# A change to a kernel

A Trainium2 kernel in Tile. Each change is traced through the code before it is run; then its result is given, and at the end why.

## The inputs

From the reference program:

~~~python
kernel_name = 'mk_seq_preln_d1_jaxref_r8_56d71a'
_drawn_inputs = setup_inputs
def setup_inputs(seed: int=0):
    np.random.seed(seed)
    _w = jnp.asarray
    def _L0_attn_setup():
        import math
        import jax, jax.numpy as jnp
        import numpy as np
        B, T, H = (2, 256, 128)
        NH, WINDOW = (16, 32)
        HD = H // NH
        key = jax.random.key(seed)
        ks = jax.random.split(key, 4)
        x = jax.random.normal(ks[0], (B, T, H), dtype=jnp.float32)
        W_qkv = jax.random.normal(ks[1], (H, 3 * H), dtype=jnp.float32) * (1.0 / math.sqrt(H))
        b_qkv = jnp.zeros((3 * H,), dtype=jnp.float32)
        W_out = jax.random.normal(ks[2], (H, H), dtype=jnp.float32) * (1.0 / math.sqrt(H))
        b_out = jnp.zeros((H,), dtype=jnp.float32)
        return {'x': x, 'W_qkv': W_qkv, 'b_qkv': b_qkv, 'W_out': W_out, 'b_out': b_out}
    _L0_attn_in = _L0_attn_setup()
    def _L0_ffn_setup():
        import jax, jax.numpy as jnp
        import numpy as np
        DIM = 128
        HID = 512
        E = 8
        TOPK = 2
        ALPHA = 2.0
        B, T = (1, 256)
        DOWN_SCALE = 0.01
        key = jax.random.key(seed)
        ks = jax.random.split(key, 8)
        s = 1.0 / np.sqrt(DIM)
        sh = 1.0 / np.sqrt(HID)
        return {'x': jax.random.normal(ks[0], (B, T, DIM), jnp.float32), 'w_router': jax.random.uniform(ks[1], (DIM, E), jnp.float32, -s, s), 'w_up': jax.random.uniform(ks[2], (E - 1, DIM, HID), jnp.float32, -s, s), 'w_gate': jax.random.uniform(ks[3], (E - 1, DIM, HID), jnp.float32, -s, s), 'w_down': jax.random.normal(ks[4], (E - 1, HID, DIM), jnp.float32) * DOWN_SCALE, 'ws_up': jax.random.uniform(ks[5], (DIM, HID), jnp.float32, -s, s), 'ws_gate': jax.random.uniform(ks[6], (DIM, HID), jnp.float32, -s, s), 'ws_down': jax.random.normal(ks[7], (HID, DIM), jnp.float32) * DOWN_SCALE}
    _L0_ffn_in = _L0_ffn_setup()
    _d = {'L0_attn_x': _L0_attn_in['x'], 'L0_attn_W_qkv': _L0_attn_in['W_qkv'], 'L0_attn_b_qkv': _L0_attn_in['b_qkv'], 'L0_attn_W_out': _L0_attn_in['W_out'], 'L0_attn_b_out': _L0_attn_in['b_out'], 'L0_ffn_w_router': _L0_ffn_in['w_router'], 'L0_ffn_w_up': _L0_ffn_in['w_up'], 'L0_ffn_w_gate': _L0_ffn_in['w_gate'], 'L0_ffn_w_down': _L0_ffn_in['w_down'], 'L0_ffn_ws_up': _L0_ffn_in['ws_up'], 'L0_ffn_ws_gate': _L0_ffn_in['ws_gate'], 'L0_ffn_ws_down': _L0_ffn_in['ws_down']}
    _x0 = _d['L0_attn_x']
    _d['L0_attn_x'] = jax.random.normal(jax.random.fold_in(jax.random.key(seed), 1), (8, 512, 128), dtype=_x0.dtype)
    del _x0
    return _d
def setup_inputs(seed=0):
    import zlib
    import numpy as np
    out = dict(_drawn_inputs(seed))
    spreads = {'L0_attn_b_qkv': (0.0, 0.1), 'L0_attn_b_out': (0.0, 0.1)}
    factors = {'L0_ffn_w_router': 3.015,
     'L0_ffn_w_up': 2.869,
     'L0_ffn_w_gate': 2.977,
     'L0_ffn_w_down': 2.875}
    for name, (base, spread) in spreads.items():
        noise = np.random.default_rng([zlib.crc32(name.encode()), seed]).standard_normal(out[name].shape)
        drawn = base * np.exp(spread * noise) if base else spread * noise
        out[name] = jnp.asarray(drawn.astype(out[name].dtype))
    for name, factor in factors.items():
        out[name] = (out[name] * factor).astype(out[name].dtype)
    return out
~~~

## The kernel

This version passes the check below.

~~~python
import math
from contextlib import ExitStack
import concourse.bass as bass
import concourse.tile as tile
from concourse import mybir
from concourse.bass import ds
from concourse.masks import make_identity
from concourse._compat import with_exitstack
F32 = mybir.dt.float32
F32R = mybir.dt.float32r
BF16 = mybir.dt.bfloat16
I32 = mybir.dt.int32
AF = mybir.ActivationFunctionType
ALU = mybir.AluOpType
AX = mybir.AxisListType
PSUM = bass.MemoryType.PSUM
DRAM = bass.MemoryType.DRAM
P = 128
NEG = -1.0e30
WARM = (10, 2, 4)
FILL = (0, 1, 1, 1, 1, 1, 1, 0, 2, 0, 1, 1, 0)
def attention(ctx, tc, ps, x, wpk_d, x2a, rows, x2nT, lg, ident, late_setup, filler, man):
    nc = tc.nc
    B, T, D = x.shape
    TH = 256
    HB = T // TH
    NT2 = TH // P
    NQ = TH // 32
    NH = B * HB
    NU = NH * 4
    KC = TH + 32
    SC = 1.0 / math.sqrt(8.0)
    with ExitStack() as c:
        w1 = c.enter_context(tc.tile_pool(name="a_w1", bufs=1))
        w2 = c.enter_context(tc.tile_pool(name="a_w2", bufs=2))
        w3 = c.enter_context(tc.tile_pool(name="a_w3", bufs=3))
        dp = c.enter_context(tc.tile_pool(name="a_dp", bufs=3, space=DRAM))
        dp1 = c.enter_context(tc.tile_pool(name="a_dp1", bufs=1, space=DRAM))
        st = {}
        nhalf = w1.tile([P, NT2], F32, name="nhalf")
        wpk = w1.tile([P, wpk_d.shape[1]], F32, name="wpk")
        wqkv, wout, bo, wr, bqk = (
            wpk[:, 0:384], wpk[:, 384:512], wpk[:, 512:640], wpk[:, 640:648], wpk[:, 648:651]
        )
        qb_t = [w1.tile([P, 2, 4, 4, TH], BF16, name=f"qbd{i}") for i in range(2)]
        kb_t = [w1.tile([P, 2, 4, KC], BF16, name=f"kb{i}") for i in range(2)]
        vs_t = [w1.tile([P, NT2, 288], F32, name=f"vs{i}") for i in range(2)]
        v2_t = [w1.tile([P, NQ * 144 + 56], F32, name=f"v2{i}") for i in range(2)]
        vd_t = [dp1.tile([T + 32, 288], F32, name=f"vd{i}") for i in range(3)]
        mk = w1.tile([P, 96], BF16, name="mk")
        def xslice(H):
            return x2a[:, NT2 * H : NT2 * H + NT2, :]
        def load_x(H):
            b, hf = divmod(H, HB)
            nc.sync.dma_start(xslice(H), x[b, TH * hf : TH * hf + TH].rearrange("(t p) d -> p t d", p=P))
        def ln_stats(src, H, tag, fast=False):
            st_ = w2.tile([P, NT2, 6], F32, tag=f"st{tag}", name=f"st{tag}_{H}")
            mv = w2.tile([P, NT2, 2], F32, tag=f"mv{tag}", name=f"mv{tag}_{H}")
            ve = w2.tile([P, NT2], F32, tag=f"ve{tag}", name=f"ve{tag}_{H}")
            rs = w2.tile([P, NT2], F32, tag=f"rs{tag}", name=f"rs{tag}_{H}")
            for t in range(NT2):
                nc.vector.bn_stats(st_[:, t, :], src[:, t])
            for t in range(NT2):
                nc.vector.bn_aggr(mv[:, t, :], st_[:, t, :])
            (nc.vector if fast else nc.gpsimd).tensor_scalar(ve, mv[:, :, 1], 1e-5, None, op0=ALU.add)
            nc.gpsimd.tensor_tensor(rs, ve, nhalf, op=ALU.pow)
            st["ln", tag, H] = mv, rs
        def ln_norm(src, dst, H, tag):
            mv, rs = st.pop(("ln", tag, H))
            for t in range(NT2):
                if t % 2 == 0 or H < 3:
                    nc.vector.tensor_scalar(
                        dst[:, t], src[:, t], mv[:, t, 0:1], rs[:, t : t + 1], op0=ALU.subtract, op1=ALU.mult
                    )
                    continue
                nm = w2.tile([P, 1], F32, tag=f"nm{tag}", name=f"nm{tag}_{H}")
                nc.vector.scalar_tensor_tensor(nm, mv[:, t, 0:1], -1.0, rs[:, t : t + 1], op0=ALU.mult, op1=ALU.mult)
                nc.scalar.activation(dst[:, t], src[:, t], AF.Identity, bias=nm, scale=rs[:, t : t + 1])
        def prep_n(H):
            xn = w2.tile([P, NT2, D], F32, tag="xn", name=f"xn{H}")
            ln_norm(xslice(H), xn, H, "a")
            st["xn", H] = xn
        def prep_b(H):
            xn = st.pop(("xn", H))
            pt = ps.tile([P, 512], F32, tag="m", bufs=2, name=f"pxT{H}")
            for t in range(NT2):
                nc.tensor.transpose(pt[:, P * t : P * t + P], xn[:, t], ident)
            xT = w2.tile([P, TH], F32, tag="xT", name=f"xT{H}")
            nc.scalar.copy(xT, pt[:, :TH])
            st["xT", H] = xT
            st["qk", H] = w2.tile([P, 2, 4, TH], BF16, tag="qk", name=f"qk{H}")
            st["d", H, 0] = dp.tile([2, P, 3, TH], BF16, tag="qd", name=f"qd{H}")
            if H % HB == 0:
                st["kd", H // HB] = dp.tile([2, P, 3, T], BF16, tag="kd", name=f"kd{H}")
            st["d", H, 1] = st["kd", H // HB][:, :, :, TH * (H % HB) : TH * (H % HB) + TH]
        def prep_c(H, w):
            pq = ps.tile([P, 512], F32, tag="m", bufs=2, name=f"pq{H}_{w}")[:, :TH]
            nc.tensor.matmul(pq, wqkv[:, P * w : P * w + P], st["xT", H], start=True, stop=True)
            p3 = st["qk", H][:, w]
            hi = p3[:, 2 * w]
            rm = w2.tile([P, TH], F32, tag="rm", name=f"rm{H}_{w}")
            ro = rm
            if w == 0:
                hi, ro, pq = (
                    hi.rearrange("p (q n) -> p n q", q=32),
                    rm.rearrange("p (q n) -> p n q", q=32),
                    pq.rearrange("p (n q) -> p n q", q=32),
                )
            nc.scalar.activation(hi, pq, AF.Identity, bias=bqk[:, w : w + 1])
            st["c", H, w] = (ro, pq, hi, rm)
        def prep_s(H, *ws, fast=False):
            r = []
            for w in ws:
                ro, pq, hi, rm = st.pop(("c", H, w))
                nc.vector.scalar_tensor_tensor(ro, pq, bqk[:, w : w + 1], hi, op0=ALU.add, op1=ALU.subtract)
                p3 = st["qk", H][:, w]
                h, h2, m, l = (p3[:, k] for k in ((0, 1, 2, 3), (2, 3, 1, 0))[w])
                (nc.scalar.copy if fast else nc.gpsimd.tensor_copy)(m, rm)
                r.append((rm, h, h2, m, l))
            for rm, h, h2, m, l in r:
                nc.vector.tensor_copy(h2, h)
            for rm, h, h2, m, l in r:
                (nc.vector if fast else nc.gpsimd).tensor_sub(l, rm, m)
        def write_qk(H, w):
            for k in (1, 0):
                o = k if w else 1 - k
                nc.sync.dma_start(st["d", H, w][k], st["qk", H][:, w, o : o + 3])
        def prep_d(H):
            xT = st.pop(("xT", H))
            pv = ps.tile([P, 512], F32, tag="m", bufs=2, name=f"pv{H}")
            for t in range(NT2):
                nc.tensor.matmul(
                    pv[:, P * t : P * t + P], xT[:, P * t : P * t + P], wqkv[:, 2 * P : 3 * P],
                    start=True, stop=True,
                )
            for g2 in range(2):
                nc.scalar.copy(
                    vs_t[H % 2].rearrange("p t (a gp b h e) -> p a b t gp h e", a=2, gp=2, b=2, e=9)[:, g2, g2][
                        :, :, :, :, 0:8
                    ],
                    pv[:, : P * NT2].rearrange("p (t gp b h e) -> p b t gp h e", t=NT2, gp=2, b=2, e=8)[:, g2],
                )
        def write_v(H):
            b, hf = divmod(H, HB)
            nc.sync.dma_start(
                vd_t[b % 3][32 + TH * hf : 32 + TH * hf + TH, :].rearrange("(t p) e -> p t e", p=P), vs_t[H % 2]
            )
        def load_k(H):
            b, hf = divmod(H, HB)
            src = st["kd", b].rearrange("c (g r) s t -> (r s) (c g) t", g=4)
            o = 0 if hf else 32
            nc.sync.dma_start(
                kb_t[H % 2][0:96].rearrange("p c g t -> p (c g) t")[:, :, o:KC],
                src[:, :, TH * hf + o - 32 : TH * hf + TH],
            )
        def load_q(H):
            qb = qb_t[H % 2]
            for h4 in range(4):
                nc.sync.dma_start(
                    qb[24 * h4 : 24 * h4 + 24].rearrange("p c g h t -> p (c g) h t")[:, :, h4, :],
                    st["d", H, 0].rearrange("c (g h d) s t -> h (d s) (c g) t", g=4, h=4)[h4],
                )
        def load_v(H):
            b, hf = divmod(H, HB)
            vd = vd_t[b % 3]
            for g2 in range(2):
                src = bass.AP(
                    tensor=vd.tensor,
                    offset=vd.offset + TH * hf * 288 + g2 * 144,
                    ap=[[288, 64], [32 * 288, NQ], [1, 144]],
                )
                nc.sync.dma_start(
                    v2_t[H % 2][64 * g2 : 64 * g2 + 64, : 144 * NQ].rearrange("p (n e) -> p n e", e=144), src
                )
        def scores(i):
            H, n = divmod(i, 4)
            qb, kb = qb_t[H % 2], kb_t[H % 2]
            psc = ps.tile([P, 2, 4, 64], F32, tag="s", bufs=2, name=f"ps{i}")
            for j in range(2):
                tq = 2 * n + j
                for g in range(4):
                    for cc in range(2):
                        r = P if cc == j else 96
                        nc.tensor.matmul(
                            psc[:, j, g, :],
                            qb[0:r, cc, g].rearrange("p h (q n) -> p n (h q)", q=32)[:, tq],
                            kb[0:r, cc, g, 32 * tq : 32 * tq + 64],
                            start=cc == 0, stop=cc == 1,
                        )
            st["ps", i] = psc
        def softmax_a(i):
            pss = st.pop(("ps", i)).rearrange("p j g c -> p (j g) c")
            mx = w3.tile([P, 8], F32, tag="mx", name=f"mx{i}")
            nc.vector.tensor_reduce(mx, pss, axis=AX.X, op=ALU.max)
            st["mx", i] = pss, mx
        def softmax_s(i):
            pss, mx = st.pop(("mx", i))
            sm = w3.tile([P, 8, 64], F32, tag="sm", name=f"sm{i}")
            nc.vector.tensor_tensor(sm, pss, mx.unsqueeze(2).broadcast_to([P, 8, 64]), op=ALU.subtract)
            st["sm", i] = sm
        def softmax_b(i):
            pe = w3.tile([P, 512], F32, tag="pe", name=f"pe{i}")
            nc.scalar.activation(pe, st.pop(("sm", i)).rearrange("p s c -> p (s c)"), AF.Exp, scale=SC)
            st["pe", i] = pe
        def transp(i):
            pe = st.pop(("pe", i))
            ptp = ps.tile([P, 512], F32, tag="t", bufs=2, name=f"pt{i}")
            for k in range(4):
                nc.tensor.transpose(ptp[:, P * k : P * k + P], pe[:, P * k : P * k + P], ident)
            st["ptp", i] = ptp
        def transp_b(i):
            pT = w3.tile([P, 512], F32, tag="pT", name=f"pT{i}")
            nc.scalar.copy(pT, st.pop(("ptp", i)))
            st["pT", i] = pT
        def attv(i):
            H, n = divmod(i, 4)
            pT = st.pop(("pT", i))
            v2 = v2_t[H % 2]
            pa = ps.tile([P, 2, 2, P], F32, tag="v", bufs=1, name=f"pa{i}")
            for j in range(2):
                for gp in range(2):
                    k = 2 * j + gp
                    nc.tensor.matmul(
                        pa[:, j, gp],
                        pT[:, P * k : P * k + P],
                        v2[:, 144 * (2 * n + j) + 72 * gp : 144 * (2 * n + j) + 72 * gp + P],
                        start=True, stop=True,
                    )
            st["pa", i] = pa
        def attv_b(i):
            pa = st.pop(("pa", i))
            if i % 2 == 0:
                st["av", i // 2] = w3.tile([P, 2, 8, 9], F32, tag="av", name=f"av{i}")
            av = st["av", i // 2]
            for h4 in range(4):
                nc.scalar.copy(
                    av[32 * h4 : 32 * h4 + 32, i % 2].rearrange("p (a b) e -> p a b e", b=2),
                    pa[32 * h4 : 32 * h4 + 32, :, :, :72].rearrange("p j a (b h e) -> p (j a) b h e", b=2, e=9)[
                        :, :, :, h4
                    ],
                )
        def post_a(k):
            avs = st["av", k].rearrange("p u s e -> p (u s) e")
            rc = w3.tile([P, 16], F32, tag="rc", name=f"rc{k}")
            nc.vector.reciprocal(rc, avs[:, :, 8])
            ob = w3.tile([P, 128], F32, tag="ob", name=f"ob{k}")
            nc.gpsimd.tensor_tensor(
                ob.rearrange("p (s e) -> p s e", e=8), avs[:, :, 0:8],
                rc.unsqueeze(2).broadcast_to([P, 16, 8]), op=ALU.mult,
            )
            st["ob", k] = ob
        def post_b(k):
            oT = w3.tile([P, 128], F32, tag="oT", name=f"oT{k}")
            nc.vector.transpose(oT, st.pop(("ob", k)))
            st["oT", k] = oT
        def post_c(k):
            po = ps.tile([P, 512], F32, tag="o", bufs=1, name=f"po{k}")
            nc.tensor.matmul(po[:, :D], st.pop(("oT", k)), wout, start=True, stop=True)
            st["po", k] = po
        def post_d(k):
            nc.vector.tensor_add(x2a[:, k], x2a[:, k], st.pop(("po", k))[:, :D])
        def add_bo(H):
            nc.gpsimd.tensor_add(xslice(H), xslice(H), bo.unsqueeze(1).broadcast_to([P, NT2, D]))
        def rsl(H):
            return rows[:, NT2 * H : NT2 * H + NT2, 0:D]
        def router(H):
            pt = ps.tile([P, 512], F32, tag="o", bufs=1, name=f"pyT{H}")
            for t in range(NT2):
                nc.tensor.transpose(pt[:, P * t : P * t + P], rsl(H)[:, t], ident)
            nc.scalar.copy(x2nT[:, TH * H : TH * H + TH], pt[:, :TH])
        def router_b(H):
            pl = ps.tile([P, 512], F32, tag="o", bufs=1, name=f"pl{H}")
            for t in range(NT2):
                k = NT2 * H + t
                nc.tensor.matmul(pl[:, 8 * t : 8 * t + 8], x2nT[:, P * k : P * k + P], wr, start=True, stop=True)
            nc.scalar.copy(
                lg[:, NT2 * H : NT2 * H + NT2, :], pl[:, : 8 * NT2].rearrange("p (t e) -> p t e", e=8)
            )
        def setup_k(i):
            k = kb_t[i]
            for cc in range(2):
                m = k[96:128, cc]
                nc.vector.tensor_copy(
                    m[:, :, :TH].rearrange("p g (n q) -> p g n q", q=64),
                    mk[96:128, 32 * cc : 32 * cc + 64].unsqueeze(1).unsqueeze(1).broadcast_to([32, 4, TH // 64, 64]),
                )
                nc.vector.tensor_copy(
                    m[:, :, TH:KC], mk[96:128, 32 * cc : 32 * cc + 32].unsqueeze(1).broadcast_to([32, 4, 32])
                )
            if i == 0:
                nc.vector.memset(k[0:96].rearrange("p c g t -> p (c g) t")[:, :, 0:32], 0.0)
                nc.vector.memset(k[96:128, 0, :, 0:32], NEG)
        def zero_q(i, cc):
            nc.gpsimd.memset(qb_t[i][0:96, cc].bitcast(F32), 0.0)
        def ones_v(i):
            for g2 in range(2):
                nc.gpsimd.memset(
                    vs_t[i].rearrange("p t (a gp b h e) -> p a b t gp h e", a=2, gp=2, b=2, e=9)[:, g2, g2][
                        :, :, :, :, 8:9
                    ],
                    1.0,
                )
        man1 = ExitStack()
        man1.enter_context(tc.manual_schedule())
        load_x(0)
        nc.sync.dma_start(wpk, wpk_d)
        load_x(1)
        nc.vector.memset(nhalf, -0.5)
        mkf = w1.tile([P, 64], F32, name="mkf")
        nc.vector.memset(mkf[96:128], 0.0)
        nc.vector.memset(vs_t[0], 0.0)
        pw = ps.tile([P, 512], F32, tag="s", bufs=2, name="warm")
        def warm(n):
            for k in range(n):
                nc.tensor.matmul(
                    pw, nc.const_aps.tensor(1.0, [P, P], BF16), nc.const_aps.tensor(1.0, [P, 512], BF16),
                    start=True, stop=True,
                )
        warm(WARM[0])
        make_identity(nc, ident)
        prv, own = mkf[96:128, 0:32], mkf[96:128, 32:64]
        nc.gpsimd.affine_select(prv, prv, pattern=[[1, 32]], base=0, channel_multiplier=-1, compare_op=ALU.is_gt, fill=NEG)
        nc.gpsimd.affine_select(own, own, pattern=[[-1, 32]], base=0, channel_multiplier=1, compare_op=ALU.is_ge, fill=NEG)
        nc.scalar.copy(
            qb_t[0][96:128, 0, 0].rearrange("p h (q n) -> p h q n", q=32),
            ident[96:128, 96:128].unsqueeze(1).unsqueeze(3).broadcast_to([32, 4, 32, NQ]),
        )
        nc.scalar.copy(
            qb_t[0][0:96, 1].rearrange("p g h t -> p (g h t)").bitcast(F32), nc.const_aps.tensor(0.0, [96, 8 * TH], F32)
        )
        for i in range(3):
            nc.sync.dma_start(vd_t[i][0:32, :], vs_t[0][0:32, 0, :])
        qi = qb_t[0][96:128, 0, 0].rearrange("p h t -> p (h t)").unsqueeze(1)
        nc.sync.dma_start(
            qb_t[0][96:128].rearrange("p c g h t -> p (c g) (h t)")[:, 1:8], qi.broadcast_to([32, 7, 4 * TH])
        )
        nc.sync.dma_start(
            qb_t[1][96:128].rearrange("p c g h t -> p (c g) (h t)"), qi.broadcast_to([32, 8, 4 * TH])
        )
        load_x(2)
        load_x(3)
        nc.vector.tensor_copy(mk[96:128, 0:64], mkf[96:128])
        nc.vector.tensor_copy(mk[96:128, 64:96], prv)
        ln_stats(xslice(0), 0, "a", True)
        prep_n(0)
        prep_b(0)
        bvb = w1.tile([P, P], F32, name="bvb")
        nc.vector.tensor_copy(bvb, bqk[:, 2:3].broadcast_to([P, P]))
        ln_stats(xslice(1), 1, "a", True)
        prep_n(1)
        prep_c(0, 0)
        prep_c(0, 1)
        zero_q(0, 0)
        prep_s(0, 0, 1, fast=True)
        write_qk(0, 0)
        write_qk(0, 1)
        ln_stats(xslice(2), 2, "a", True)
        ones_v(0)
        prep_b(1)
        prep_d(0)
        pb = ps.tile([P, 512], F32, tag="o", bufs=1, name="pb")
        nc.tensor.matmul(pb[:, :D], bvb, wout, start=True, stop=True)
        nc.vector.tensor_add(bo, bo, pb[:, :D])
        prep_c(1, 1)
        prep_c(1, 0)
        prep_n(2)
        load_q(0)
        load_k(0)
        prep_s(1, 1, 0, fast=True)
        prep_b(2)
        setup_k(0)
        nc.vector.memset(vs_t[1], 0.0)
        ones_v(1)
        zero_q(1, 0)
        zero_q(1, 1)
        write_qk(1, 1)
        write_qk(1, 0)
        prep_d(1)
        prep_c(2, 1)
        prep_c(2, 0)
        write_v(0)
        load_k(1)
        load_q(1)
        load_v(0)
        write_v(1)
        warm(WARM[1])
        setup_k(1)
        for v in v2_t:
            nc.vector.memset(v[:, NQ * 144 :], 0.0)
        warm(WARM[2])
        def ok(H):
            return 0 <= H < NH
        def even(i, d):
            return i >= d and (i - d) % 2 == 0 and (i - d) // 2 < 2 * NH
        for i in range(NU + len(FILL)):
            H, n = divmod(i, 4)
            if i == NU:
                man1.close()
                man.enter_context(tc.manual_schedule(engines={mybir.EngineType.PE}))
            if 0 <= i - 4 < NU:
                attv_b(i - 4)
            if 0 <= i - 1 < NU:
                softmax_b(i - 1)
            if 0 <= i - 2 < NU:
                transp(i - 2)
                transp_b(i - 2)
            if i < NU:
                scores(i)
            if even(i, 8):
                post_d((i - 8) // 2)
            if n in (2, 3) and ok(H + 2):
                prep_s(H + 2, 3 - n)
            if n == 0 and ok(H + 4):
                load_x(H + 4)
            if n == 1 and ok(H + 3):
                ln_stats(xslice(H + 3), H + 3, "a")
            if n == 0 and ok(H - 3):
                ln_stats(xslice(H - 3), H - 3, "b")
            if n == 0 and H and ok(H + 2):
                prep_b(H + 2)
            if n in (1, 2) and H and ok(H + 2):
                prep_c(H + 2, 2 - n)
            if n == 3 and ok(H + 2):
                prep_d(H + 2)
            if n == 2 and ok(H - 3):
                router(H - 3)
            if n == 0 and ok(H - 4):
                router_b(H - 4)
            if n == 3 and ok(H + 3):
                prep_n(H + 3)
            if n == 1 and ok(H - 3):
                ln_norm(xslice(H - 3), rsl(H - 3), H - 3, "b")
            if n == 3 and ok(H + 2):
                write_qk(H + 2, 1)
            if n == 0 and H and ok(H + 1):
                write_qk(H + 1, 0)
                write_v(H + 1)
                load_k(H + 1)
            if n == 1 and H and ok(H + 1):
                load_q(H + 1)
            if n == 3 and ok(H + 1):
                load_v(H + 1)
            if n == 1 and ok(H):
                add_bo(H)
            if i < NU:
                softmax_a(i)
            if even(i, 6):
                post_a((i - 6) // 2)
            if even(i, 7):
                post_b((i - 7) // 2)
            if i < NU:
                softmax_s(i)
            if 0 <= i - 3 < NU:
                attv(i - 3)
            if even(i, 7):
                post_c((i - 7) // 2)
            if i >= NU:
                filler(FILL[i - NU])
            if i >= 13 and i % 4 == 1:
                late_setup((i - 13) // 4)
SL = 256
HL = 128
def ffn(ctx, tc, ps, sh, x2a, rows, x2nT, lg, ident, xs_d, w_ug, w_down, out, NT, NH):
    nc = tc.nc
    D = 128
    NB = NT // P
    U32 = mybir.dt.uint32
    NE = w_ug.shape[0]
    NF = max((NT + (HL - 1) * (NE - j) - j) // SL for j in range(NE + 1))
    NS = NF + NE
    split, filler, sg_t, man, shs = sh
    with ExitStack() as c:
        w1 = c.enter_context(tc.tile_pool(name="b_w1", bufs=1))
        w2 = c.enter_context(tc.tile_pool(name="b_w2", bufs=2))
        w3 = c.enter_context(tc.tile_pool(name="b_w3", bufs=3))
        w6 = c.enter_context(tc.tile_pool(name="b_w6", bufs=6))
        S3 = [P, NB, 8]
        k8 = w1.tile([P, 8], F32, name="k8")
        nc.gpsimd.iota(k8, pattern=[[-1, 8]], base=8, channel_multiplier=0, allow_small_or_imprecise_dtypes=True)
        sid = w1.tile([P, NS], F32, name="sid")
        for o, n in ((0, NF), (NF, NE)):
            nc.gpsimd.iota(
                sid[:, o : o + n], pattern=[[1, n]], base=0, channel_multiplier=0, allow_small_or_imprecise_dtypes=True
            )
        pid = w1.tile([P, 1], F32, name="pid")
        nc.gpsimd.iota(pid, pattern=[[0, 1]], base=0, channel_multiplier=1, allow_small_or_imprecise_dtypes=True)
        uo = w1.tile([P, 2, P], BF16, name="uo")
        uof = w1.tile([P, P], F32, name="uof")
        nc.vector.memset(uof, 1.0)
        nc.vector.tensor_copy(uo[:, 1], uof)
        nc.gpsimd.affine_select(uof, uof, pattern=[[1, P]], base=0, channel_multiplier=-1, compare_op=ALU.is_gt, fill=0.0)
        nc.vector.tensor_copy(uo[:, 0], uof)
        smk = w1.tile([P, 8, NB], F32, name="smk")
        nc.vector.memset(smk, 1.0)
        nc.vector.memset(smk[:, :, 0:1], 0.0)
        def t3(n):
            return w1.tile(S3, F32, name=n)
        mx = w1.tile([P, NB], F32, name="r_mx")
        nc.vector.tensor_reduce(mx, lg, axis=AX.X, op=ALU.max)
        filler(3)
        ex = t3("r_ex")
        nc.vector.tensor_tensor(ex, lg, mx.unsqueeze(2).broadcast_to(S3), op=ALU.subtract)
        with tc.issue_after(shs["silu"].ins):
            nc.scalar.activation(ex.rearrange("p b e -> p (b e)"), ex.rearrange("p b e -> p (b e)"), AF.Exp)
        me = w1.tile([P, NB], F32, name="r_me")
        nc.vector.tensor_reduce(me, ex, axis=AX.X, op=ALU.max)
        oh = t3("r_oh")
        nc.vector.tensor_tensor(oh, ex, me.unsqueeze(2).broadcast_to(S3), op=ALU.is_ge)
        nc.vector.tensor_tensor(oh, oh, k8.unsqueeze(1).broadcast_to(S3), op=ALU.mult)
        km = w1.tile([P, NB], F32, name="r_km")
        nc.vector.tensor_reduce(km, oh, axis=AX.X, op=ALU.max)
        nc.vector.tensor_tensor(oh, oh, km.unsqueeze(2).broadcast_to(S3), op=ALU.is_equal)
        ohb = w1.tile(S3, BF16, name="r_ohb")
        nc.vector.tensor_copy(ohb, oh)
        filler(5)
        pr = ps.tile([P, 2, NB * 8], F32, tag="o", bufs=1, name="pr")
        for i in range(2):
            nc.tensor.matmul(
                pr[:, i], uo[:, i], ohb.rearrange("p b e -> p (b e)"), start=True, stop=True
            )
        tot = w1.tile([P, 8, NB], F32, name="r_tot")
        nc.vector.tensor_copy(tot, pr[:, 1].rearrange("p (b e) -> p e b", e=8))
        inc = w1.tile([P, 8, NB], F32, name="r_inc")
        nc.vector.tensor_tensor_scan(
            inc.rearrange("p e b -> p (e b)"), smk.rearrange("p e b -> p (e b)"), tot.rearrange("p e b -> p (e b)"),
            0.0, op0=ALU.mult, op1=ALU.add,
        )
        one8 = w1.tile([P, 8], F32, name="r_one8")
        nc.vector.memset(one8, 1.0)
        def blocks(n, sc, of):
            i = w1.tile([P, 8], I32, name=f"r_{n}i")
            nc.vector.tensor_scalar(i, inc[:, :, NB - 1], sc, of, op0=ALU.mult, op1=ALU.add)
            f = w1.tile([P, 8], F32, name=f"r_{n}f")
            nc.vector.tensor_copy(f, i)
            return f
        def sums(n, f):
            u = w1.tile([P, 8], F32, name=f"r_{n}u")
            nc.vector.tensor_tensor_scan(u, one8, f, 0.0, op0=ALU.mult, op1=ALU.add)
            return u
        hf = blocks("h", 1.0 / HL, 0.5 - 0.5 / HL)
        pf = blocks("p", 1.0 / SL, -0.5 / SL)
        hu = sums("h", hf)
        base = w1.tile([P, 8], F32, name="r_base")
        nc.vector.tensor_sub(base, hu, hf)
        nc.vector.memset(base[:, 7:8], float(NH))
        tin = w1.tile([P, 8, NB], F32, name="r_tin")
        nc.vector.tensor_sub(tin, inc, tot)
        off = w1.tile([P, 8, NB], F32, name="r_off")
        nc.vector.scalar_tensor_tensor(
            off, base.unsqueeze(2).broadcast_to([P, 8, NB]), float(HL), tin, op0=ALU.mult, op1=ALU.add
        )
        ps3 = t3("r_ps3")
        nc.vector.tensor_tensor(
            ps3, pr[:, 0].rearrange("p (b e) -> p b e", e=8), off.rearrange("p e b -> p b e"), op=ALU.add
        )
        nc.vector.tensor_mul(ps3, ps3, oh)
        posf = w1.tile([P, NB], F32, name="r_posf")
        nc.vector.tensor_reduce(posf, ps3, axis=AX.X, op=ALU.add)
        pos = w1.tile([P, NB], U32, name="r_pos")
        last = nc.vector.tensor_copy(pos, posf)
        sm = w1.tile([P, NB], F32, name="r_sm")
        nc.vector.tensor_reduce(sm, ex, axis=AX.X, op=ALU.add)
        nc.vector.reciprocal(sm, sm)
        nc.vector.scalar_tensor_tensor(rows[:, :, D + 1], me, 2.0, sm, op0=ALU.mult, op1=ALU.mult)
        sc = []
        for k in range(NB):
            i = nc.gpsimd.indirect_dma_start(
                xs_d, bass.IndirectOffsetOnAxis(ap=pos[:, k : k + 1], axis=0), rows[:, k, :], None,
                bounds_check=NH * HL - 1, oob_is_err=False,
            )
            for j in sc:
                tc.declare_no_dep(i.ins, j.ins, reason="distinct rows")
            sc.append(i)
        of = w1.tile([P, 8], F32, name="r_of")
        nc.vector.scalar_tensor_tensor(of, pf, -2.0, hf, op0=ALU.mult, op1=ALU.add)
        pu, ou = sums("p", pf), sums("o", of)
        npu = w1.tile([P, 2], I32, name="r_npu")
        nc.vector.tensor_copy(npu[:, 0:1], pu[:, 6:7])
        nc.vector.tensor_copy(npu[:, 1:2], ou[:, 6:7])
        nc.vector.tensor_scalar(of, of, float(HL), None, op0=ALU.mult)
        nc.vector.tensor_scalar(pf, pf, float(SL), None, op0=ALU.mult)
        cmp = w1.tile([P, NS, 7], F32, name="r_cmp")
        sta = w1.tile([P, NS], F32, name="r_sta")
        nc.vector.tensor_scalar(sta[:, 0:NF], sid[:, 0:NF], float(SL), None, op0=ALU.mult)
        nc.vector.tensor_scalar(sta[:, NF:], sid[:, NF:], float(HL), pf[:, 0:1], op0=ALU.mult, op1=ALU.add)
        for o, n, t in ((0, NF, pu), (NF, NE, ou)):
            nc.vector.tensor_tensor(
                cmp[:, o : o + n], sid[:, o : o + n].unsqueeze(2).broadcast_to([P, n, 7]),
                t[:, 0:7].unsqueeze(1).broadcast_to([P, n, 7]), op=ALU.is_ge,
            )
        eidf = w1.tile([P, NS], F32, name="r_eidf")
        nc.vector.tensor_reduce(eidf, cmp[:, :, 0:6], axis=AX.X, op=ALU.add)
        eid = w1.tile([P, NS], I32, name="r_eid")
        nc.vector.tensor_copy(eid, eidf)
        wix = w1.tile([P, NS], U32, name="r_wix")
        nc.vector.tensor_scalar(eidf, eidf, float(P), pid, op0=ALU.mult, op1=ALU.add)
        nc.vector.tensor_copy(wix, eidf)
        for o, n, w in ((0, NF, of[:, 0:7]), (NF, NE, pf[:, 1:8])):
            nc.vector.tensor_mul(cmp[:, o : o + n], cmp[:, o : o + n], w.unsqueeze(1).broadcast_to([P, n, 7]))
        stf = w1.tile([P, NS], F32, name="r_stf")
        nc.vector.tensor_reduce(stf, cmp, axis=AX.X, op=ALU.add)
        nc.vector.tensor_add(stf, stf, sta)
        sti = w1.tile([P, NS], I32, name="r_sti")
        nc.vector.tensor_scalar(sti, stf, float((NH - 2) * HL), None, op0=ALU.min)
        filler(1 << 20)
        man.close()
        wd = w1.tile([P, NE, 4, D], F32, name="wd")
        for e in range(NE):
            nc.sync.dma_start(wd[:, e], w_down[e].rearrange("(c p) d -> p c d", p=P))
        wrow = w_ug.rearrange("e p i n -> (e p) (i n)")
        scat = []
        st = {}
        NT2 = SL // P
        def rows_of(s):
            return SL if s < NF else HL
        def sl_load(s):
            xs = w6.tile([P, NT2, 132], F32, tag="xs", name=f"xs{s}")
            r = nc.sync.value_load(sti[0:1, s : s + 1], min_val=0, max_val=(NH - 2) * HL)
            n = rows_of(s)
            nc.sync.dma_start(xs[:, 0 : n // P], xs_d[ds(r, n), :].rearrange("(t p) c -> p t c", p=P))
            st["xs", s] = xs
        def sl_gather(s):
            wf = w3.tile([P, 2 * 512], F32, tag="wf", name=f"wf{s}")
            nc.gpsimd.indirect_dma_start(
                wf, None, wrow, bass.IndirectOffsetOnAxis(ap=wix[:, s : s + 1], axis=0),
                bounds_check=NE * P - 1, oob_is_err=False,
            )
            st["wf", s] = wf
        def sl_split(s):
            if rows_of(s) == HL:
                return
            wf = st.pop(("wf", s))
            wh = w2.tile([P, 2, 2 * 512], F32R, tag="wh", name=f"wh{s}")
            nc.scalar.copy(wh[:, 0], wf)
            nc.vector.tensor_sub(wh[:, 1], wf, wh[:, 0].bitcast(F32))
            st["wh", s] = wh
        def sl_x(s):
            xs = st["xs", s]
            pt = ps.tile([P, SL], F32, tag="o", bufs=1, name=f"sx{s}")
            n = rows_of(s)
            for t in range(n // P):
                nc.tensor.transpose(pt[:, P * t : P * t + P], xs[:, t, 0:D], ident)
            if n == HL:
                xf = w3.tile([P, HL], F32, tag="xsf", name=f"xsf{s}")
                nc.scalar.copy(xf, pt[:, 0:HL])
                st["xh", s] = xf
                return
            xh = w3.tile([P, 2, SL], F32R, tag="xsh", name=f"xsh{s}")
            nc.scalar.copy(xh[:, 0], pt)
            nc.vector.tensor_sub(xh[:, 1], pt, xh[:, 0].bitcast(F32))
            st["xh", s] = xh
        def sl_up(s, q):
            n = rows_of(s)
            xh = st["xh", s]
            w = st["wf", s] if n == HL else st["wh", s]
            if q == 0:
                st["hT", s] = w3.tile([P, 4, SL], F32, tag="ehT", name=f"ehT{s}")
            pu = []
            for i in (1, 0):
                p = ps.tile([P, 2, SL], F32, tag="ms"[q], bufs=2, name=f"eu{s}_{q}_{i}")
                for c in range(2):
                    o = 512 * i + P * (2 * q + c)
                    if n == HL:
                        nc.tensor.matmul(p[:, c, 0:HL], w[:, o : o + P], xh, start=True, stop=True)
                        continue
                    for k, (a, d) in enumerate(((0, 0), (0, 1), (1, 0))):
                        nc.tensor.matmul(p[:, c], w[:, a, o : o + P], xh[:, d], start=k == 0, stop=k == 2)
                pu.append(p[:, :, 0:n])
            sg = sg_t(f"e{s}_{q}").rearrange("p (c n) -> p c n", c=2)[:, :, 0:n]
            nc.scalar.activation(sg, pu[0], AF.Silu)
            nc.vector.tensor_mul(st["hT", s][:, 2 * q : 2 * q + 2, 0:n], pu[1], sg)
        def sl_down(s):
            xs, hT = st.pop(("xs", s)), st.pop(("hT", s))
            ev = nc.tensor.value_load(eid[0:1, s : s + 1], min_val=0, max_val=NE - 1)
            yo = w3.tile([P, NT2, D], F32, tag="yo", name=f"yo{s}")
            for t in range(rows_of(s) // P):
                py = ps.tile([P, D], F32, tag="vt"[t], bufs=t + 1, name=f"ey{s}_{t}")
                for k in range(4):
                    nc.tensor.matmul(
                        py, hT[:, k, P * t : P * t + P], wd[:, ds(ev, 1), k, :].rearrange("p o n -> p (o n)"),
                        start=k == 0, stop=k == 3,
                    )
                nc.vector.tensor_scalar(yo[:, t], py, xs[:, t, D + 1 : D + 2], None, op0=ALU.mult)
                o = nc.gpsimd.indirect_dma_start(
                    out, bass.IndirectOffsetOnAxis(ap=xs[:, t, D : D + 1].bitcast(U32), axis=0), yo[:, t], None,
                    bounds_check=NT - 1, oob_is_err=False, compute_op=ALU.add,
                )
                for j in scat:
                    tc.declare_no_dep(o.ins, j.ins, reason="distinct rows")
                scat.append(o)
        def slots(q):
            LA = 3
            for s in q[:LA]:
                sl_load(s)
                sl_gather(s)
            sl_split(q[0])
            with tc.manual_schedule(engines={mybir.EngineType.PE}):
                sl_x(q[0])
                for i in range(len(q) + 1):
                    for s in q[i + LA : i + LA + 1]:
                        sl_load(s)
                        sl_gather(s)
                    nxt = q[i + 1 : i + 2]
                    for s in nxt:
                        sl_split(s)
                    for s in q[i : i + 1]:
                        sl_up(s, 0)
                    for s in nxt:
                        sl_x(s)
                    for s in q[i : i + 1]:
                        sl_up(s, 1)
                    if i > 0:
                        sl_down(q[i - 1])
        F0, O0 = NT // SL - 2, NE // 2
        full, odd = (nc.values_load(npu[0:1, i : i + 1], min_val=0, max_val=m) for i, m in ((0, NF), (1, NE)))
        slots([*range(F0), *range(NF, NF + O0)])
        for cnt, lo, hi, o in ((full, F0, F0 + 1, 0), (full, F0 + 1, NF, 0), (odd, O0, NE, NF)):
            with tc.If(cnt > lo):
                slots([*range(o + lo, o + hi)])
@with_exitstack
def tile_block(
    ctx: ExitStack,
    tc: tile.TileContext,
    x, wpk, w_ug, w_down, ws_ug, ws_down,
    out,
):
    nc = tc.nc
    B, T, D = x.shape
    NT = B * T
    NH = (NT + w_ug.shape[0] * (HL - 1)) // HL + 2
    cp = ctx.enter_context(tc.tile_pool(name="cp", bufs=1))
    dr = ctx.enter_context(tc.tile_pool(name="dr", bufs=1, space=DRAM))
    ident = cp.tile([P, P], F32, name="ident")
    x2a = cp.tile([P, NT // P, D], F32, name="x2a")
    rows = cp.tile([P, NT // P, 132], F32, name="rows")
    x2nT = cp.tile([P, NT], F32, name="x2nT")
    lg = cp.tile([P, NT // P, 8], F32, name="lg")
    z = cp.tile([P, 132], F32, name="z")
    xs_d = dr.tile([NH * HL, 132], F32, name="xs_d")
    ps = ctx.enter_context(tc.tile_pool(name="ps", bufs=1, space=PSUM))
    shp = ctx.enter_context(tc.tile_pool(name="shp", bufs=1))
    wsh = shp.tile([P, 2, 2, 512], F32R, name="wsh")
    wsd = shp.tile([P, 4, D], F32, name="wsd")
    def sg_t(n):
        return shp.tile([P, 512], F32, tag="sg", bufs=3, name=f"sg{n}")
    def xh_t(b):
        return shp.tile([P, 2, 512], F32R, tag="xh", bufs=2, name=f"xh{b}")
    def hT_t(b):
        return shp.tile([P, 4, 512], F32, tag="hT", bufs=2, name=f"hT{b}")
    def split(src, hi, lo, k):
        (nc.scalar.copy if k % 2 == 0 else nc.gpsimd.tensor_copy)(hi, src)
        nc.vector.tensor_sub(lo, src, hi.bitcast(F32))
    shs = {}
    outf = out.rearrange("b t d -> (b t) d")
    def sh_split(b):
        xh = xh_t(b)
        split(x2nT[:, 512 * b : 512 * b + 512], xh[:, 0], xh[:, 1], 0)
        hT = hT_t(b)
        return xh, hT
    def sh_hidden(b, hc, xh, hT):
        pu = []
        for i in (1, 0):
            p = ps.tile([P, 512], F32, tag="ms"[hc % 2], bufs=2, name=f"su{b}_{hc}_{i}")
            for k, (a, d) in enumerate(((0, 0), (0, 1), (1, 0))):
                nc.tensor.matmul(
                    p, wsh[:, i, a, P * hc : P * hc + P], xh[:, d], start=k == 0, stop=k == 2
                )
            pu.append(p)
        sg = sg_t(f"{b}_{hc}")
        shs["silu"] = nc.scalar.activation(sg, pu[0], AF.Silu)
        nc.vector.tensor_mul(hT[:, hc], pu[1], sg)
    def sh_down(b, hT, t):
        if t == 0:
            shs["py"] = ps.tile([P, 4, D], F32, tag="v", bufs=1, name=f"sy{b}")
        py = shs["py"]
        for hc in range(4):
            nc.tensor.matmul(
                py[:, t], hT[:, hc, P * t : P * t + P], wsd[:, hc], start=hc == 0, stop=hc == 3
            )
        if t < 3:
            return
        nc.vector.tensor_add(x2a[:, 4 * b : 4 * b + 4], x2a[:, 4 * b : 4 * b + 4], py)
        nc.sync.dma_start(
            outf[512 * b : 512 * b + 512].rearrange("(t p) d -> p t d", p=P), x2a[:, 4 * b : 4 * b + 4]
        )
    def chunks():
        prev = None
        nbk = NT // 512
        for b in range(nbk + 1):
            cur = (b,) + sh_split(b) if b < nbk else None
            if cur:
                sh_hidden(b, 0, *cur[1:])
                yield
            if prev:
                for t in range(4):
                    sh_down(prev[0], prev[2], t)
                    yield
            if cur:
                for hc in range(1, 4):
                    sh_hidden(b, hc, *cur[1:])
                    yield
            prev = cur
    gen = chunks()
    def filler(n):
        for _ in range(n):
            if next(gen, 0) == 0:
                return
    NXC = 8
    def late_setup(k):
        if k == 0:
            nc.vector.memset(z, 0.0)
            nc.gpsimd.iota(z[:, D : D + 1].bitcast(I32), pattern=[[0, 1]], base=1 << 20, channel_multiplier=0)
            nc.gpsimd.iota(rows[:, :, D : D + 1].bitcast(I32), pattern=[[P, NT // P], [0, 1]], base=0, channel_multiplier=1)
            nc.vector.memset(rows[:, :, D + 2 :], 0.0)
            for i in range(2):
                shs[i] = sg_t(f"w{i}")
                nc.sync.dma_start(shs[i], ws_ug[:, i])
            nc.sync.dma_start(wsd, ws_down.rearrange("(c p) d -> p c d", p=P))
        elif k <= NXC:
            nb = NH * HL // P
            o, e = nb * (k - 1) // NXC, nb * k // NXC
            nc.sync.dma_start(
                xs_d[P * o : P * e].rearrange("(s p) c -> p s c", p=P), z.unsqueeze(1).broadcast_to([P, e - o, 132])
            )
            if k < 3:
                nc.scalar.copy(wsh[:, k - 1, 0], shs[k - 1])
            elif k < 5:
                nc.vector.tensor_sub(wsh[:, k - 3, 1], shs[k - 3], wsh[:, k - 3, 0].bitcast(F32))
    man = ExitStack()
    attention(ctx, tc, ps, x, wpk, x2a, rows, x2nT, lg, ident, late_setup, filler, man)
    ffn(
        ctx, tc, ps, (split, filler, sg_t, man, shs), x2a, rows, x2nT, lg, ident, xs_d,
        w_ug, w_down, out.rearrange("b t d -> (b t) d"), NT, NH,
    )
def layout(i):
    import numpy as np
    def perm(w):
        return w.reshape((4, 4, 8) + w.shape[1:]).swapaxes(0, 1).reshape(w.shape)
    i = {k.split("_", 2)[2]: np.asarray(v) for k, v in i.items()}
    bq, bk, bv = i["b_qkv"].reshape(3, 128)
    wpk = np.concatenate(
        [
            i["W_qkv"], perm(i["W_out"]), np.broadcast_to(i["b_out"], (128, 128)), i["w_router"],
            np.stack([bq, bk, perm(bv)], axis=1),
        ],
        axis=1,
    )
    return {
        "x": i["x"], "wpk": wpk, "w_ug": np.stack([i["w_up"], i["w_gate"]], axis=2), "w_down": i["w_down"],
        "ws_ug": np.stack([i["ws_up"], i["ws_gate"]], axis=1), "ws_down": i["ws_down"],
    }
_OUTS = [((8, 512, 128), "float32")]
def kernel(**inputs):
    import numpy as _np
    import concourse.bacc as _bacc
    import concourse.tile as _tile
    from concourse import mybir as _mybir
    from concourse.bass_utils import run_bass_kernel_spmd as _run
    nc = _bacc.Bacc("TRN2", target_bir_lowering=False, num_devices=1)
    arrays, args = {}, []
    for name, a in layout(inputs).items():
        a = _np.ascontiguousarray(a)
        arrays[f"in_{name}_dram"] = a
        args.append(nc.dram_tensor(f"in_{name}_dram", a.shape, _mybir.dt.from_np(a.dtype), kind="ExternalInput").ap())
    for i, (shape, dtype) in enumerate(_OUTS):
        dt = _mybir.dt.from_np(_np.dtype(dtype))
        args.append(nc.dram_tensor(f"out_{i}_dram", shape, dt, kind="ExternalOutput").ap())
    with _tile.TileContext(nc, schedule_with_timeline_sim=True) as tc:
        tile_block(tc, *args)
    r = _run(nc, [arrays], core_ids=[0])
    got = tuple(r.results[0][f"out_{i}_dram"] for i in range(len(_OUTS)))
    return got[0]
~~~

## The check

Each version is built for the chip and then run in the instruction-level simulator with its race detector on. The run must end, and the outputs must be finite and agree with the reference within bounds. A version can fail by a data race, a semaphore race, a deadlock, NaN or inf, wrong values, a read of memory that it has not written, or a refusal by the build. The simulator fills memory that was never written with NaN and refuses most reads of bytes that still belong to an earlier tile. Tile gives a tile its slot at its first write; tiles of one tag take their slots in the order in which the code first writes them, while other ready work may be reordered; a deadlock over slots is found when the kernel is built.

## Change 1, to the kernel above

~~~diff
--- before.py
+++ after.py
@@ -355,7 +355,6 @@
         write_qk(0, 0)
         write_qk(0, 1)
         ln_stats(xslice(2), 2, "a", True)
-        ones_v(0)
         prep_b(1)
         prep_d(0)
         pb = ps.tile([P, 512], F32, tag="o", bufs=1, name="pb")
@@ -363,14 +362,13 @@
         nc.vector.tensor_add(bo, bo, pb[:, :D])
         prep_c(1, 1)
         prep_c(1, 0)
+        warm(WARM[1])
         prep_n(2)
         load_q(0)
         load_k(0)
         prep_s(1, 1, 0, fast=True)
         prep_b(2)
         setup_k(0)
-        nc.vector.memset(vs_t[1], 0.0)
-        ones_v(1)
         zero_q(1, 0)
         zero_q(1, 1)
         write_qk(1, 1)
@@ -383,7 +381,6 @@
         load_q(1)
         load_v(0)
         write_v(1)
-        warm(WARM[1])
         setup_k(1)
         for v in v2_t:
             nc.vector.memset(v[:, NQ * 144 :], 0.0)
~~~

### Trace

1. The hunks in order.
 - Hunk 1 deletes `ones_v(0)`, a GpSimd memset of element 8 of each nine-element head group in `vs_t[0]` (SBUF, pool `a_w1`, shape [128, 2, 288] fp32).
 - Hunk 2 inserts `warm(WARM[1])`, two matmuls into `pw` (PSUM tag "s"), after `prep_c(1, 0)`. It also deletes `nc.vector.memset(vs_t[1], 0.0)` and `ones_v(1)`.
 - Hunk 3 deletes the old `warm(WARM[1])` after `write_v(1)`.

2. Moved warm-up. `pw` takes one of the two "s" slots at `warm(WARM[0])`. Both `warm(WARM[1])` and `warm(WARM[2])` still precede the first `scores(i)`. With bufs=2, `ps0` takes the other slot and `ps1` takes pw's slot after the last warm matmul, which is `warm(WARM[2])` and has not moved. The operands are bf16 constants, [128,128] and [128,512], and the output is 512 fp32, one bank. Nothing reads `pw`. Can the PE stall in a cycle? The matmuls need only a slot already held, so they wait on nothing new. This place closes on `warm(WARM[2])`.

3. Who else writes `vs_t[0]` element 8? The writers of `vs_t` are the memset at the start, `prep_d` and `ones_v`. `prep_d` ends its destination with `[:, :, :, :, 0:8]`, so it writes elements 0 to 7 only. After the edit element 8 of every group in `vs_t[0]` therefore stays at 0.0 from `nc.vector.memset(vs_t[0], 0.0)`. Later even halves reuse the same buffer through `vs_t[H % 2]` with the same writer, so it is 0.0 there too.

4. Follow it for H=0. `write_v(0)` sends all 288 elements to `vd_t[0]` rows 32 to 287. The earlier DMA put zeros in rows 0 to 31. `load_v(0)` reads rows 0 to 287 into `v2_t[0]`, partitions 0-63 with elements 0-143 and 64-127 with elements 144-287. `attv(0)` multiplies `pT` by 128 columns of `v2`, and columns 9h+8 of the first 72 are the row-sum columns. With zeros in them each sum is exactly 0.0, since `pe` is finite.

5. Do the sums reach a division? `attv_b` copies `pa[..., :72]` split as (b h e) with e=9 into `av`, so `avs[:, :, 8]` is the sum. `post_a(0)`, at i=6, runs `nc.vector.reciprocal(rc, avs[:, :, 8])` on 0.0, which gives inf. The product with `avs[:, :, 0:8]` is then inf or NaN in `ob`, and it goes through `post_b`, `post_c` and `post_d` into `x2a`. Does the softmax have another normaliser? `softmax_b` uses only `AF.Exp` with no accumulator output, so nothing else supplies the sum. This failure is certain on every schedule.

6. `vs_t[1]`. Its only remaining writer is `prep_d(H)` for odd H. The view splits 288 as a=2, gp=2, b=2, four heads, e=9. `[:, g2, g2]` selects a=b=0 and a=b=1, elements 0 to 7. Per t that is 2·2·4·8 = 128 of 288 elements. The other 160 (144 off-diagonal ones and 16 sum positions) have no writer.

7. `write_v(1)` reads the whole of `vs_t[1]` into `vd_t[0]` rows 288 to 543, including those 160 elements per t. Never-written bytes hold NaN in the simulator, so NaN goes to DRAM. `load_v(1)` then brings it into `v2_t[1]`, and the PE contracts over partitions: an off-diagonal NaN poisons whole sums. Even H=2 reads rows from `TH * hf` on, and for a later batch half the 32 overlap rows come from the other half's buffer, so the poison spreads further.

8. Is step 7 a refused read or a NaN? No earlier tile is visible as the owner of these bytes, since `vs_t` comes from a bufs=1 pool with unique names. The stated treatment of unwritten bytes is a NaN fill, whereas refusal applies to an earlier tile's bytes. A strict check on the DMA source would call it a read of unwritten memory, and that is the main alternative.

9. Other readers of the removed writes. `v2_t` tails still get their memset at `v[:, NQ * 144 :]`. The three DMAs into `vd_t[i][0:32]` read only `vs_t[0]`, after its memset. Tile derives ordering from the remaining accesses, so no wait needed by other instructions was carried by the deleted lines.

10. Weighing. Two faults are certain: NaN leaving `vs_t[1]` at `write_v(1)`, and the reciprocal of zero at `post_a(0)`. The first is issued before the loop, the second follows at i=6, and both end in non-finite values. Forecast: NaN or inf on the way or in the output, with an unwritten-read report as the lesser possibility.

Verdict before the run: it produces NaN or inf (chance of passing: 2 in 100).

### Result

The version read memory that it had not written, or went out of bounds.

~~~text
RuntimeError: Attempt to read data for sbuf tensor vs1_95 (id: 21) accessed memory that's partially uninitialized
~~~

## Why change 1 failed

Another version passed the same check. Against the failing version:

~~~diff
--- before.py
+++ after.py
@@ -17,7 +17,7 @@
 DRAM = bass.MemoryType.DRAM
 P = 128
 NEG = -1.0e30
-WARM = (10, 2, 4)
+WARM = (10, 4, 6, 3)
 FILL = (0, 1, 1, 1, 1, 1, 1, 0, 2, 0, 1, 1, 0)
 def attention(ctx, tc, ps, x, wpk_d, x2a, rows, x2nT, lg, ident, late_setup, filler, man):
     nc = tc.nc
@@ -341,6 +341,9 @@
         load_x(3)
         nc.vector.tensor_copy(mk[96:128, 0:64], mkf[96:128])
         nc.vector.tensor_copy(mk[96:128, 64:96], prv)
+        nc.vector.memset(vs_t[1], 0.0)
+        ones_v(0)
+        ones_v(1)
         ln_stats(xslice(0), 0, "a", True)
         prep_n(0)
         prep_b(0)
@@ -403,6 +406,8 @@
                 transp_b(i - 2)
             if i < NU:
                 scores(i)
+            if i < 3:
+                warm(WARM[3])
             if even(i, 8):
                 post_d((i - 8) // 2)
             if n in (2, 3) and ok(H + 2):
~~~

The message names `vs1_95`, the tile `vs_t[1]` (`name=f"vs{i}"`). The change deletes `nc.vector.memset(vs_t[1], 0.0)` and `ones_v(1)`. That leaves `prep_d(H)` for odd H as the only writer. Its destination is `[:, g2, g2]` with `0:8`, so it covers 2·2·4·8 = 128 of 288 elements per t. The other 160 (144 in the off-diagonal blocks, 16 sum positions) have no writer.

`write_v(1)` passes the whole of `vs_t[1]` to a DMA. The message names no instruction, but `write_v` for odd H is the only reader of that tile, so `write_v(1)` is very likely the one refused. The deciding rule comes from the message: a DMA's read of an SBUF tile that covers partly unwritten bytes is refused.

The repair's `nc.vector.memset(vs_t[1], 0.0)` and `ones_v(1)` stand before `prep_d(1)` and fill those 160. `ones_v(0)` cures a second fault in the failing version: zero row sums going into `nc.vector.reciprocal`. The passing version has neither fault. This is a real cure, since the zeros and ones are operands of `attv`.

By the code a chip would be harmed too (not run). Odd halves would multiply leftover bytes. Even halves would divide by zero.

The trace in hindsight. The forecast missed: it expected NaN or inf, while the run was refused at a read of unwritten bytes. Steps 6 and 7 still found the cause.

Step 1, "each nine-element head group": `ones_v` writes 16 of the 32 groups per t. Step 7, "the poison spreads further": even halves read rows 0 to 287 of their batch's `vd_t`, filled only from `vs_t[0]`; odd halves read rows 256 to 543, and their overlap rows 256 to 287 are clean. Step 8, "refusal applies to an earlier tile's bytes": the message refuses unwritten bytes. Step 10, "both end in non-finite values": the first ends in a refusal, and `post_a(0)` was not reported.

Step 8 rested on a guess about the checker. The result settles that doubt; the zero division in step 5 rests on the code alone.

To carry over. When a change removes a memset or constant fill from a tile that later writers fill through a strided view, count the elements those writers cover against what the first whole-tile read takes. If some are left over and that read is a DMA's, as here, expect the read itself to be refused before any NaN can travel.
